# A change to a kernel

A Trainium2 kernel in raw Bass. Each change is traced through the code before it is run; then its result is given, and at the end why.

## The inputs

From the reference program:

~~~python
kernel_name = 'mk_perceiver_d2_seqx_r4_fcc7f2'
~~~

The reference program's inputs, by name, type and shape:

~~~text
x: float32 [32, 64, 256]
ctx_1024: float32 [32, 256, 256]
itok_BxS_0_511: int32 [32, 64]
fside_SxS2_0: float32 [64, 256]
L0_xattn_w_kv_comp: float32 [256, 64]
L0_xattn_w_q_down: float32 [256, 96]
L0_xattn_w_q_up: float32 [96, 1024]
L0_xattn_w_q_rope: float32 [96, 1024]
L0_xattn_w_k_up: float32 [64, 1024]
L0_xattn_w_k_rope: float32 [64, 64]
L0_xattn_w_v_up: float32 [64, 1024]
L0_xattn_w_out: float32 [1024, 256]
L0_attn_W_in: float32 [1024, 256]
L0_attn_conv_w: float32 [512, 4]
L0_attn_conv_b: float32 [512]
L0_attn_W_x: float32 [96, 512]
L0_attn_W_dt: float32 [512, 64]
L0_attn_b_dt: float32 [512]
L0_attn_A_log: float32 [512, 16]
L0_attn_Dp: float32 [512]
L0_attn_W_out: float32 [256, 512]
L0_ffn_gate_w: float32 [64, 256]
L0_ffn_gate_b: float32 [64]
L0_ffn_w1: float32 [64, 176, 256]
L0_ffn_w2: float32 [64, 256, 176]
L0_ffn_w3: float32 [64, 176, 256]
L0_ffn_ws1: float32 [352, 256]
L0_ffn_ws2: float32 [256, 352]
L0_ffn_ws3: float32 [352, 256]
L1_xattn_Wq: float32 [16, 256, 16]
L1_xattn_bq: float32 [16, 16]
L1_xattn_Wk: float32 [16, 256, 16]
L1_xattn_bk: float32 [16, 16]
L1_xattn_Wv: float32 [16, 256, 16]
L1_xattn_bv: float32 [16, 16]
L1_xattn_Wo: float32 [256, 256]
L1_xattn_bo: float32 [256]
L1_attn_Wq: float32 [256, 256]
L1_attn_Wk: float32 [256, 256]
L1_attn_Wv: float32 [256, 256]
L1_attn_Wo: float32 [256, 256]
L1_ffn_w_router: float32 [256, 64]
L1_ffn_b_router: float32 [64]
L1_ffn_we_gate: float32 [64, 256, 128]
L1_ffn_we_up: float32 [64, 256, 128]
L1_ffn_we_down: float32 [64, 128, 256]
L1_ffn_ws_gate: float32 [256, 128]
L1_ffn_ws_up: float32 [256, 128]
L1_ffn_ws_down: float32 [128, 256]
~~~

## The kernel

This version passes the check below. Parts that the changes do not touch are left out, as marked.

~~~python
from contextlib import ExitStack
import numpy as np
import concourse.bass as bass
from concourse import mybir
F32 = mybir.dt.float32
I32 = mybir.dt.int32
U32 = mybir.dt.uint32
ALU = mybir.AluOpType
ACT = mybir.ActivationFunctionType
AX_X = mybir.AxisListType.X
P = 128
B, S, D = 32, 64, 256
# ... lines 13 to 22 left out
DI, NST, DTR, KC = 512, 16, 64, 4
NCH = DI // P
GT = 512
# ... lines 26 to 43 left out
    def sem(self, name, u=0):
        if (name, u) not in self.sems:
            self.sems[name, u] = self.nc.alloc_semaphore(f"{self.name}_{name}{u}")
        return self.sems[name, u]
def bc(ap, shape):
    return ap.broadcast_to(shape)
class LayerNorm:
# ... lines 51 to 93 left out
    def scalar_tile(self, a, p, u, out):
        st = self.st
        a.wait_ge(st.sem("xs_free", u), p + 1)
        carry_waits(a, st.sem("passed_act"))
        a.activation(out, self.psT[:, 0:D].rearrange("p (k n) -> p k n", k=KD), ACT.Copy).then_inc(st.sem("xnT_ready", u), 1)
def pipelined(eng, front, back, n=NT // 2):
    front(0, 0)
    with eng.Fori(0, n - 1) as p:
# ... lines 102 to 108 left out
def in_steps(eng, parts, n, R):
    lag = len(parts) - 1
    def step(p, j, first=0, last=lag):
# ... lines 112 to 118 left out
    with eng.Fori(0, n - 1) as p:
# ... lines 120 to 123 left out
def carry_waits(eng, passed):
    eng.sem_inc(passed, 1)
def stage_mla(nc, e, d):
    st = Stage(nc, "a")
    sb, ps, sem = st.sb, st.ps, st.sem
# ... lines 129 to 131 left out
    with st.ctx:
# ... lines 133 to 179 left out
        with nc.Block() as block:
# ... lines 181 to 227 left out
            def _(a):
                a.wait_ge(sem("prep"), 1)
                for k in range(KD):
                    a.activation(wk[:, k, KVC:W2], psk[:, 0, k * RD:(k + 1) * RD], ACT.Copy).then_inc(sem("prep_copied"), 1)
                for k in range(2):
                    a.activation(wq[:, 8 * k:8 * k + 8, 0:KVC], psk[0:QC, 1 + k, :].rearrange("p (h c) -> p h c", h=8),
                                 ACT.Copy).then_inc(sem("prep_copied"), 1)
                for r in range(4):
                    a.wait_ge(sem("wo_prod"), r + 1)
                    a.activation(wo[:, 2 * r:2 * r + 2, :], psm[:, 0:2, 0:D], ACT.Copy).then_inc(sem("wo_copied"), 1)
                with a.Fori(0, NT // 2) as p:
                    for u in range(2):
                        a.wait_ge(sem("keys_done", u), p + 1)
                        a.wait_ge(sem("tab_stored", u), 16 * p)
                        a.activation(tab[:, u, :, 0:KVC], psk[:, u, :].rearrange("p (j c) -> p j c", j=4)[:, :, 0:KVC],
                                     ACT.Copy).then_inc(sem("nope", u), 1)
                        a.wait_ge(sem("mean_done", u), p + 1)
                        a.wait_ge(sem("mean_stored", u), 16 * p)
                        a.activation(mrow[:, u, :, :].rearrange("p b c -> p (b c)"), psm[0:1, u, 0:2 * W2],
                                     ACT.Copy).then_inc(sem("mean_copied", u), 1)
# ... lines 248 to 300 left out
        with nc.Block() as block:
            @block.gpsimd
            def _(g):
                def front(p, u):
                    g.wait_ge(sem("idxt", u), p + 1)
                    g.wait_ge(sem("o_lat", u), p)
                    carry_waits(g, sem("passed_pool"))
# ... lines 308 to 353 left out
            def _(a):
                def front(p, u):
# ... lines 356 to 359 left out
                    a.activation(qc[:, u, :], ln.psT[0:QC, D:D + P], ACT.Copy).then_inc(sem("qc"), 1)
                    a.wait_ge(sem("q_done"), t + 1)
                    a.wait_ge(sem("scores", u), p)
                    a.activation(q[:, u].rearrange("p h c -> p (h c)"), psk[:, :, :].rearrange("p n c -> p (n c)"), ACT.Copy).then_inc(sem("q", u), 1)
                def back(p, u):
# ... lines 365 to 367 left out
                    a.activation(oT[:, u].rearrange("p n c -> p (n c)"), psm[:, :, :].rearrange("p n c -> p (n c)"), ACT.Copy).then_inc(sem("oT"), 1)
# ... lines 369 to 375 left out
                    ln.vector_tile(v, p, u)
                def back(p, u):
                    t = 2 * p + u
                    v.wait_ge(sem("kg", u), 48 * (p + 1))
                    kk = kg[:, u, :, KVC:W2]
                    v.tensor_tensor(kra[:, u, 0], kk, bc(cosq[:, None, :], [P, LOOK, RD]), ALU.mult).then_inc(sem("kra", u), 1)
                    v.tensor_tensor(kra[:, u, 1, :, 0:hf], kk[:, :, hf:RD], bc(sinq[:, None, 0:hf], [P, LOOK, hf]), ALU.mult).then_inc(sem("kra", u), 1)
                    v.tensor_tensor(kra[:, u, 1, :, hf:RD], kk[:, :, 0:hf], bc(sinq[:, None, hf:RD], [P, LOOK, hf]), ALU.mult).then_inc(sem("kra", u), 1)
                    v.wait_ge(sem("kra", u), 3 * p + 3)
                    v.tensor_tensor(kk, kra[:, u, 0], kra[:, u, 1], ALU.add).then_inc(sem("kr", u), 1)
                    v.wait_ge(sem("kr", u), p + 1)
                    v.wait_ge(sem("q", u), p + 1)
                    for j in range(LOOK - 1):
                        v.tensor_tensor(prod[:, :, :], q[:, u], bc(kg[:, u, j:j + 1, :], [P, H, W2]), ALU.mult).then_inc(sem("prod"), 1)
                        v.wait_ge(sem("prod"), 2 * t + j + 1)
                        v.tensor_reduce(sc[:, u, :, j], prod[:, :, :], AX_X, ALU.add).then_inc(sem("sdot", u), 1)
                        v.wait_ge(sem("sdot", u), 2 * p + j + 1)
                    v.wait_ge(sem("prod2", u), p + 1)
                    v.tensor_reduce(sc[:, u, :, 2], prod2[:, :, :], AX_X, ALU.add).then_inc(sem("prod2_used", u), 1)
                    v.wait_ge(sem("prod2_used", u), p + 1)
                    s3 = sc[:, u, :, 0:LOOK]
                    v.scalar_tensor_tensor(s3, s3, SCALE, bc(seen[:, bass.ds(t, 1), :], [P, H, LOOK]),
                                           ALU.mult, ALU.add).then_inc(sem("scores", u), 1)
                    v.wait_ge(sem("scores", u), p + 1)
                    v.tensor_reduce(mx[:, u, 0, :], s3, AX_X, ALU.max).then_inc(sem("smax", u), 1)
                    v.wait_ge(sem("smax", u), p + 1)
                    v.tensor_tensor(s3, s3, bc(mx[:, u, 0, :, None], [P, H, LOOK]), ALU.subtract).then_inc(sem("shifted", u), 1)
                    v.wait_ge(sem("exp", u), p + 1)
                    v.tensor_reduce(mx[:, u, 1, :], s3, AX_X, ALU.add).then_inc(sem("ssum", u), 1)
                    v.wait_ge(sem("ssum", u), p + 1)
                    v.reciprocal(mx[:, u, 2, :], mx[:, u, 1, :]).then_inc(sem("srec", u), 1)
                    v.wait_ge(sem("srec", u), p + 1)
                    v.tensor_tensor(s3, s3, bc(mx[:, u, 2, :, None], [P, H, LOOK]), ALU.mult).then_inc(sem("probs", u), 1)
                    v.wait_ge(sem("ol", u), 3 * p + 3)
                    v.tensor_tensor(ol[:, u, 0], ol[:, u, 0], ol[:, u, 1], ALU.add).then_inc(sem("osum", u), 1)
                    v.wait_ge(sem("osum", u), p + 1)
                    v.tensor_tensor(ol[:, u, 0], ol[:, u, 0], ol[:, u, 2], ALU.add).then_inc(sem("o_lat", u), 1)
                    v.wait_ge(sem("y_done"), t + 1)
                    v.tensor_tensor(X[:, bass.ds(t, 1), :].rearrange("p o d -> p (o d)"), X[:, bass.ds(t, 1), :].rearrange("p o d -> p (o d)"),
                                    aux[:, 0:D], ALU.add).then_inc(sem("x_added"), 1)
                ln.vector_stats(v)
                pipelined(v, front, back)
def stage_mamba(nc, e, d):
    st = Stage(nc, "b")
    sb, ps, sem = st.sb, st.ps, st.sem
    X, ident = e["X"], e["ident"]
    NB, CQ = GT // S, 2
    NQ = NST // CQ
    HB, DB = 8, 4
    PG, PD = NQ * NCH // HB, NQ * NCH // DB
    LP = S + KC - 1
    with st.ctx:
        win = sb("win", [P, KD, 2 * DI])
        convw, convb = sb("convw", [P, NCH, KC]), sb("convb", [P, NCH])
        wx = sb("wx", [P, NCH, DTR + 2 * NST])
        wdt, bdt = sb("wdt", [DTR, DI]), sb("bdt", [P, NCH])
        A, Dp = sb("A", [P, NCH, NST]), sb("Dp", [P, NCH])
        wout = sb("wout", [P, NCH, D])
        ln = LayerNorm(st, e)
        xnT = sb("xnT", [P, KD, T])
        xcp = sb("xcp", [P, NCH, NB, LP])
        xz = sb("xz", [P, 2, 2 * NCH, GT])
        th = sb("th", [P, NCH, GT])
        delta, dx = sb("delta", [P, 2, NCH, GT]), sb("dx", [P, 2, NCH, GT])
        dbc = sb("dbc", [DTR + 2 * NST, GT])
        bcb = sb("bcb", [P, 2, 2, CQ, GT])
        dA = sb("dA", [P, DB, CQ, GT])
        h = sb("h", [P, HB, CQ, GT])
        yz = sb("yz", [P, NCH, GT])
        psy = ps("psy", [P, NCH, GT])
        psw = ps("psw", [P, 2, GT])
        pso = ps("pso", [P, 512])
        LOADS = [(win[:, :, :], d["b_win"]), (convw[:, :, :], d["b_convw"]), (convb[:, :], d["b_convb"]),
                 (wx[:, :, :], d["b_wx"]), (wdt[:, :], d["b_wdt"]), (bdt[:, :], d["b_bdt"]),
                 (A[:, :, :], d["b_alog"]), (Dp[:, :], d["b_dp"]), (wout[:, :, :], d["b_wout"])]
        W_ALL = 16 * len(LOADS)
        rows = d["bc_rows"]
        PER = (7, 6)
        def buf(t, g):
            v = t[:, bass.ds(g % 2, 1)]
# ... lines 456 to 473 stand in the diff
                for dst, src in LOADS:
                    sp.dma_start(dst, src).then_inc(sem("weights"), 16)
                def load(g, nq, first=False):
                    if nq == 0:
                        sp.wait_ge(sem("rows_stored"), 16 * (g + 1))
                    if not first:
                        last = NCH * (nq - 1) - 1
                        sp.wait_ge(sem("hc", last % HB), PG * g + last // HB + 1)
                    for k in range(2):
                        src = rows[bass.ds(g, 1), k * NST + CQ * nq:k * NST + CQ * nq + CQ, :].rearrange("o n t -> (o n t)")
                        sp.dma_start(bcb[:, nq % 2, k].rearrange("p n t -> p (n t)"), src.partition_broadcast(P)).then_inc(sem("bcast", nq % 2), 16)
                load(0, 0, True)
                load(0, 1, True)
                with sp.Fori(0, NG - 1) as g:
                    for nq in range(2, NQ):
                        load(g, nq)
                    load(g + 1, 0)
                    load(g + 1, 1)
                for nq in range(2, NQ):
                    load(NG - 1, nq)
            @block.tensor
            def _(pe):
                with pe.Fori(0, NT // 2) as p:
                    for u in range(2):
                        ln.tensor_tile(pe, p, u)
                for u in range(2):
                    pe.wait_ge(sem("xnT_ready", u), NT // 2)
                pe.wait_ge(sem("weights"), W_ALL)
                def piece(g, r):
                    if r < 8:
                        wait_bank(pe, "psw_free", g, r, 0)
                        for k in range(KD):
                            mm = pe.matmul(psw[:, r % 2, :], win[:, k, r * P:(r + 1) * P], xnT[:, k, bass.ds(GT * g, GT)],
                                           start=(k == 0), stop=(k == KD - 1))
                        mm.then_inc(sem("psw_ready", r % 2), 1)
                    elif r == 9:
                        pe.wait_ge(sem("silu"), g + 1)
                        wait_bank(pe, "psw_free", g, 8, 0)
                        for c in range(NCH):
                            mm = pe.matmul(psw[0:DTR + 2 * NST, 0, :], wx[:, c, :], buf(xz, g)[:, c, :], start=(c == 0), stop=(c == NCH - 1))
                        mm.then_inc(sem("psw_ready", 0), 1)
                    elif 10 <= r < 14:
                        c = r - 10
                        pe.wait_ge(sem("dbc"), g + 1)
                        wait_bank(pe, "psw_free", g, 9 + c, 0)
                        pe.matmul(psw[:, (9 + c) % 2, :], wdt[:, c * P:(c + 1) * P], dbc[0:DTR, :], start=True, stop=True
                                  ).then_inc(sem("psw_ready", (9 + c) % 2), 1)
                def step(g, i):
                    s, c, nq = i % HB, i % NCH, i // NCH
                    if nq == 0:
                        pe.wait_ge(sem("y", c), g)
                    pe.wait_ge(sem("hc", s), PG * g + i // HB + 1)
                    for j in range(CQ):
                        mm = pe.matmul(psy[:, c, :], ident[:, :], h[:, s, j, :], start=(nq == 0 and j == 0),
                                       stop=(nq == NQ - 1 and j == CQ - 1))
                    mm.then_inc(sem("h_free", s), 1)
                    if i == NQ * NCH - 1:
                        pe.wait_ge(sem("yz"), NCH * (g + 1))
                        for t in range(GT // P):
                            out = [pso, ln.psT][t % 2]
                            pe.wait_ge(sem("x_added", t % 2), 2 * g + t // 2)
# ... lines 535 to 541 stand in the diff
                a.wait_ge(sem("weights"), W_ALL)
                a.activation(A[:, :, :], A[:, :, :], ACT.Exp).then_inc(sem("A_exp"), 1)
                with a.Fori(0, NT // 2) as p:
                    for u in range(2):
                        ln.scalar_tile(a, p, u, xnT[:, :, bass.ds(P * (2 * p + u), P)])
                a.wait_ge(sem("pads"), 2)
                def piece(g, r):
                    if r < 8:
                        wait_bank(a, "psw_ready", g, r, 1)
                        if r < NCH:
                            a.wait_ge(sem("conv", r), g)
                            out = xcp[:, r, :, KC - 1:LP]
                        else:
                            out = buf(xz, g)[:, r, :].rearrange("p (b l) -> p b l", b=NB)
                        carry_waits(a, sem("passed_act"))
                        a.activation(out, psw[:, r % 2, :].rearrange("p (b l) -> p b l", b=NB), ACT.Copy).then_inc(sem("psw_free", r % 2), 1)
# ... lines 558 to 580 stand in the diff
                        a.activation(th[:, c, :], src, ACT.Abs, bias=bdt[:, c:c + 1]).then_inc(sem("psw_free", (9 + c) % 2), 1)
                    elif r == 14:
                        a.wait_ge(sem("psw_free", 0), 7 * g + 7)
                        a.wait_ge(sem("psw_free", 1), 6 * g + 6)
                        a.activation(th[:, :, :], th[:, :, :], ACT.Exp, scale=-1.0).then_inc(sem("sp_exp"), 1)
                        a.wait_ge(sem("sp_exp"), g + 1)
                        a.activation(th[:, :, :], th[:, :, :], ACT.Ln, bias=1.0).then_inc(sem("sp_ln"), 1)
                def step(g, i):
                    s, c, nq = i % DB, i % NCH, i // NCH
                    if i == 0:
                        a.wait_ge(sem("delta"), g + 1)
                        a.wait_ge(sem("A_neg"), 1)
                    a.wait_ge(sem("scan", s), PD * g + i // DB)
                    carry_waits(a, sem("passed_act"))
                    dv = buf(delta, g)[:, c, :].rearrange("p (b l) -> p b l", b=NB)[:, :, 1:S]
                    for j in range(CQ):
                        n = CQ * nq + j
# ... lines 598 to 604 stand in the diff
                g_.memset(dA[:, :, :, :], 0.0).then_inc(sem("pads"), 1)
                g_.memset(xcp[:, :, :, 0:KC - 1], 0.0).then_inc(sem("pads"), 1)
                def piece(g, r):
                    if r == 14:
                        g_.wait_ge(sem("sp_ln"), g + 1)
                        carry_waits(g_, sem("passed_pool"))
                        g_.tensor_tensor(buf(delta, g), buf(delta, g), th[:, :, :], ALU.add).then_inc(sem("delta"), 1)
                        g_.wait_ge(sem("delta"), g + 1)
                        carry_waits(g_, sem("passed_pool"))
                        g_.tensor_tensor(buf(dx, g), buf(delta, g), buf(xz, g)[:, 0:NCH, :], ALU.mult).then_inc(sem("dx"), 1)
                        g_.wait_ge(sem("dx"), g + 1)
                def step(g, i):
                    s, c, nq = i % HB, i % NCH, i // NCH
                    g_.wait_ge(sem("h_free", s), PG * g + i // HB)
                    if c == 0:
# ... lines 620 to 626 stand in the diff
                with v.Fori(0, NT // 2) as p:
                    for u in range(2):
                        ln.vector_tile(v, p, u)
                v.wait_ge(sem("weights"), W_ALL)
                v.wait_ge(sem("A_exp"), 1)
                v.tensor_scalar(A[:, :, :], A[:, :, :], -1.0, None, ALU.mult).then_inc(sem("A_neg"), 1)
                v.wait_ge(sem("pads"), 2)
                def piece(g, r):
                    if r < NCH:
                        wait_bank(v, "psw_free", g, r, 1)
                        acc = buf(xz, g)[:, r, :].rearrange("p (b l) -> p b l", b=NB)
                        v.tensor_scalar(acc, xcp[:, r, :, 0:S], convw[:, r, 0:1], convb[:, r:r + 1], ALU.mult, ALU.add).then_inc(sem("cv", r), 1)
                        for k in range(1, KC):
# ... lines 640 to 650 stand in the diff
                    v.wait_ge(sem("dA", q), PD * g + i // DB + 1)
                    v.wait_ge(sem("bx", s), k + 1)
                    hs = h[:, s].rearrange("p j n -> p (j n)")
                    v.tensor_tensor_scan(hs, dA[:, q].rearrange("p j n -> p (j n)"), hs, 0.0, ALU.mult, ALU.add).then_inc(sem("scan", q), 1)
                    v.wait_ge(sem("scan", q), PD * g + i // DB + 1)
                    v.tensor_tensor(h[:, s], h[:, s], bcb[:, nq % 2, 1], ALU.mult).then_inc(sem("hc", s), 1)
                    if nq == NQ - 1:
                        v.wait_ge(sem("h_free", s), k + 1)
                        if c < 2:
                            v.wait_ge(sem("out", c), 2 * g)
                        v.scalar_tensor_tensor(yz[:, c, :], buf(xz, g)[:, c, :], Dp[:, c:c + 1], psy[:, c, :], ALU.mult, ALU.add).then_inc(sem("y", c), 1)
                        v.wait_ge(sem("y", c), g + 1)
                        v.tensor_tensor(yz[:, c, :], yz[:, c, :], buf(xz, g)[:, NCH + c, :], ALU.mult).then_inc(sem("yz"), 1)
                    if i == NQ * NCH - 1:
                        for t in range(GT // P):
                            out = [pso, ln.psT][t % 2]
# ... lines 667 to 673 stand in the diff
    X, ident = e["X"], e["ident"]
    capped = layer == 0
    K = K0 if capped else K1
    NB_ = E if capped else NB1
    BW, NBW = (IH, 2) if capped else (F1, 1)
    NSB = SB0 if capped else 1
    slot_tok, xn, y = d[f"slot_tok{layer}"], d[f"xn{layer}"], d[f"y{layer}"]
    TR = NB_ // 2 if not capped else E
    NTR = NB_ // TR
    R = 4
    with st.ctx:
        xnT = sb("xnT", [P, KD, T])
        gslot = sb("gslot", [P, NT, K], U32)
        wts = sb("wts", [P, NT, K])
        ebrow = sb("ebrow", [1, NB_], U32)
        r = Stage(nc, f"m{layer}r")
        rs = r.sem
        with r.ctx:
            gw, gb = r.sb("gw", [P, KD, E]), r.sb("gb", [P, E])
            iota, ltri, ones = r.sb("iota", [P, E]), r.sb("ltri", [P, P]), r.sb("ones", [P, P])
            base, iotab = r.sb("base", [P, E]), r.sb("iotab", [P, 2])
            tokid = r.sb("tokid", [P, NT], I32)
            ln = LayerNorm(r, e)
            xts = r.sb("xts", [P, 2, KD, P])
            sc, sel = r.sb("sc", [P, NT, E]), r.sb("sel", [P, NT, E])
            ex = r.sb("ex", [P, NT, E])
            row = r.sb("row", [P, 4, NT])
            top, topi, topf = r.sb("top", [P, NT, 8]), r.sb("topi", [P, NT, 8], U32), r.sb("topf", [P, NT, 8])
            oh, pr = r.sb("oh", [P, NT, K, E]), r.sb("pr", [P, NT, K, E])
            mask = r.sb("mask", [P, NT, E])
            before = r.sb("before", [P, NT + 1, E])
            slotf = r.sb("slotf", [P, NT, K])
            sloti = r.sb("sloti", [P, NT, K], U32)
            ids, idt = r.sb("ids", [P, 2, K], U32), r.sb("idt", [P, 2], I32)
            zero = r.sb("zero", [P, NB_], I32)
            nb = r.sb("nb", [P, 4, E])
            nbi = r.sb("nbi", [P, 2, E], I32)
            ebc = r.sb("ebc", [P, 2])
            ebr = r.sb("ebr", [1, 2, P])
            gt8, gs = r.sb("gt8", [P, NT, NGR, 8]), r.sb("gs", [P, NT, NGR])
            gm = r.sb("gm", [P, NT, NGR])
            psl = r.ps("psl", [P, NT, E])
            psc = r.ps("psc", [P, NT, E])
            pst = r.ps("pst", [P, NT, E])
            LOADS = [(gw[:, :, :], d[f"m{layer}_gw"]), (gb[:, :], d[f"m{layer}_gb"].partition_broadcast(P)),
                     (iota[:, :], d["iota_e"].partition_broadcast(P)), (ltri[:, :], d["ltri"]), (ones[:, :], d["ones"]),
                     (base[:, :], d["slot_base"].partition_broadcast(P)), (iotab[:, :], d["iota_b"]), (tokid[:, :], d["tokid"])]
            W_ALL = 16 * len(LOADS)
            with nc.Block() as block:
                @block.sync
                def _(sp):
                    for dst, src in LOADS:
                        sp.dma_start(dst, src).then_inc(rs("weights"), 16)
                    sp.wait_ge(rs("zero"), 1)
                    sp.dma_start(slot_tok.rearrange("(p n) o -> p (n o)", p=P), zero[:, :]).then_inc(rs("table_clear"), 16)
                    with sp.Fori(0, NT // 2) as p:
                        for u in range(2):
                            sp.wait_ge(rs("xs_ready", u), p + 1)
                            sp.dma_start(xn.rearrange("(t p) d -> t p d", p=P)[2 * p + u], ln.xs[:, u, :]).then_inc(rs("xs_stored", u), 16)
                    for u in range(2):
                        sp.wait_ge(rs("xs_stored", u), 16 * (NT // 2))
                    sp.wait_ge(rs("table_clear"), 16)
                @block.tensor
                def _(pe):
                    pe.wait_ge(rs("weights"), W_ALL)
                    with pe.Fori(0, NT // 2) as p:
                        for u in range(2):
                            t = 2 * p + u
                            ln.tensor_tile(pe, p, u)
                            pe.wait_ge(rs("xts", u), p + 1)
                            pe.wait_ge(rs("logits_out", 1 - u), p + u)
                            for k in range(KD):
                                mm = pe.matmul(psc[:, 8 * u, :], xts[:, u, k, :], gw[:, k, :], start=(k == 0), stop=(k == KD - 1))
                            mm.then_inc(rs("logits", u), 1)
                    pe.wait_ge(rs("mask"), 1)
                    for u in range(2):
                        pe.wait_ge(rs("logits_out", u), NT // 2)
                    for n in range(2):
                        pe.matmul(psl[:, 8 * n:8 * n + 8, :].rearrange("p t e -> p (t e)"), ltri[:, :],
                                  mask[:, 8 * n:8 * n + 8, :].rearrange("p t e -> p (t e)"), start=True, stop=True)
# ... lines 754 to 764 left out
                def _(a):
                    ln.scalar_std(a)
                    with a.Fori(0, NT // 2) as p:
                        for u in range(2):
# ... lines 769 to 771 left out
                            a.activation(xts[:, u], ln.psT[:, 0:D].rearrange("p (k n) -> p k n", k=KD), ACT.Copy).then_inc(rs("xts", u), 1)
                            a.wait_ge(rs("logits", u), p + 1)
                            carry_waits(a, rs("passed_act"))
                            a.activation(sc[:, bass.ds(t, 1), :].rearrange("p o e -> p (o e)"), psc[:, 8 * u, :], ACT.Copy).then_inc(rs("logits_out", u), 1)
# ... lines 776 to 778 left out
                    else:
                        for u in range(2):
                            a.wait_ge(rs("logits_out", u), NT // 2)
                        a.activation(ex[:, :, :], sc[:, :, :], ACT.Exp, scale=-1.0).then_inc(rs("exp"), 1)
                @block.gpsimd
                def _(g):
# ... lines 785 to 788 left out
                    with g.Fori(0, NT // 2) as p:
                        for u in range(2):
                            t = 2 * p + u
                            g.wait_ge(rs("scattered", u), 16 * K * p)
                            carry_waits(g, rs("passed_pool"))
# ... lines 794 to 796 left out
                            carry_waits(g, rs("passed_pool"))
# ... lines 798 to 804 left out
                def _(v):
# ... lines 806 to 812 left out
                    with v.Fori(0, NT // 2) as p:
                        for u in range(2):
                            v.wait_ge(rs("xs_stored", u), 16 * p)
                            carry_waits(v, rs("passed_dve"))
# ... lines 817 to 909 left out
        with x.ctx:
# ... lines 911 to 925 left out
            with nc.Block() as block:
# ... lines 927 to 942 left out
                def _(g):
                    g.wait_ge(xs("tok"), NTR)
                    with g.Fori(0, NR) as p:
                        for j in range(R):
                            g.wait_ge(xs("xb", j), 16 * p)
                            g.wait_ge(xs("xb_used", j), p)
                            carry_waits(g, xs("passed_pool"))
                            g.tensor_copy(tokb[:, j, :], tok[:, bass.ds(R * p + j, 1)]).then_inc(xs("tokb", j), 1)
                            g.wait_ge(xs("tokb", j), p + 1)
                            carry_waits(g, xs("passed_pool"))
# ... lines 953 to 987 left out
                def _(a):
                    def rows(p, j):
# ... lines 990 to 992 left out
                        a.activation(xe[:, u].rearrange("p k n -> p (k n)"), psx[u][:, 0:D], ACT.Copy).then_inc(xs("xe", u), 1)
                    def gate(p, j):
# ... lines 995 to 997 left out
                        a.activation(sg[:, u], psh[u][0:BW, 0], ACT.Silu).then_inc(xs("sg", u), 1)
# ... lines 999 to 1006 left out
                def _(v):
# ... lines 1008 to 1012 left out
                    def gated(p, j):
# ... lines 1014 to 1022 left out
                    in_steps(v, [gated, outputs], NR, R)
        c = Stage(nc, f"m{layer}c")
        cs = c.sem
        with c.ctx:
# ... lines 1027 to 1033 left out
            with nc.Block() as block:
# ... lines 1035 to 1039 left out
                def _(g):
                    with g.Fori(0, NT // 2) as p:
                        for u in range(2):
                            g.wait_ge(cs("yg", u), 16 * K * p)
                            g.wait_ge(cs("yg_used", u), p)
                            carry_waits(g, cs("passed_pool"))
                            g.tensor_copy(gi[:, u, :], gslot[:, bass.ds(2 * p + u, 1), :].rearrange("p o k -> p (o k)")).then_inc(cs("gi", u), 1)
                            g.wait_ge(cs("gi", u), p + 1)
                            carry_waits(g, cs("passed_pool"))
# ... lines 1049 to 1073 left out
                def _(a):
                    with a.Fori(0, NG) as g:
                        for n in range(NSB):
# ... lines 1077 to 1080 left out
                            a.activation(sgs[:, s, :], pgu[s][0:BW, 0, :], ACT.Silu).then_inc(cs("sgs", s), 1)
                @block.vector
                def _(v):
                    with v.Fori(0, NG) as g:
# ... lines 1085 to 1093 left out
                        for t in range(4):
# ... lines 1095 to 1101 left out
                            carry_waits(v, cs("passed_dve"))
                            for k in range(K):
                                ins = v.scalar_tensor_tensor(xt, yg[:, u, k, :], wts[:, bass.ds(4 * g + t, 1), k:k + 1].rearrange("p o k -> p (o k)"),
                                                             xt, ALU.mult, ALU.add)
                                if k < K - 1:
                                    ins.then_inc(cs("acc", u), 1)
                                    v.wait_ge(cs("acc", u), (K - 1) * k_ + k + 1)
                                    carry_waits(v, cs("passed_dve"))
# ... lines 1110 to 1114 left out
def stage_cross(nc, e, d):
    st = Stage(nc, "x")
    sb, ps, sem = st.sb, st.ps, st.sem
# ... lines 1118 to 1120 left out
    with st.ctx:
# ... lines 1122 to 1140 left out
        with q.ctx:
            ln = LayerNorm(q, e)
            pq = [q.ps(f"pq{n}", [P, GT]) for n in range(2)]
            with nc.Block() as block:
# ... lines 1145 to 1164 left out
                def _(a):
# ... lines 1166 to 1170 left out
                    with a.Fori(0, NG) as g:
                        for f in range(F2):
                            a.wait_ge(qs("q_done", f), g + 1)
                            carry_waits(a, qs("passed_act"))
# ... lines 1175 to 1185 left out
        def schedule(eng, start, step, finish):
# ... lines 1187 to 1189 left out
            with eng.Fori(1, NT - 1) as p:
# ... lines 1191 to 1195 left out
        with nc.Block() as block:
# ... lines 1197 to 1205 left out
            def _(g):
                with g.Fori(0, NT) as p:
                    for u in range(2):
                        g.wait_ge(sem("s_done", u), p)
                        carry_waits(g, sem("passed_pool"))
# ... lines 1211 to 1295 left out
            def _(a):
# ... lines 1297 to 1302 left out
                def values(p, u):
                    a.wait_ge(sem("o_done", u), p)
                    a.wait_ge(sem("v_done", u), p + 1)
                    a.activation(val[:, u], psK[:, :, :], ACT.Copy).then_inc(sem("v_out"), 1)
                def exps(p, u):
                    a.wait_ge(sem("nm", u), p + 1)
                    a.wait_ge(sem("rsum", u), p)
                    for hp in range(HP):
                        ins = a.activation(s[:, u, hp, :], s[:, u, hp, :], ACT.Exp, bias=nm[:, u, hp:hp + 1], scale=ISC,
                                           accum_out=sm[:, u, hp:hp + 1])
                    ins.then_inc(sem("exp", u), 1)
                def turned(p, u, h):
                    a.wait_ge(sem("p_turned", 1), 2 * (2 * p + u) + h + 1)
                    a.activation(pT[:, u, 4 * h + 2:4 * h + 4].rearrange("p h t n -> p (h t n)"), psP[1][:, :], ACT.Copy).then_inc(sem("pT", 1), 1)
# ... lines 1317 to 1327 left out
                def step(p, u, joined, ahead):
# ... lines 1329 to 1336 left out
                    elif ahead:
# ... lines 1338 to 1342 left out
            def _(v):
                def scores(p, u, ahead):
# ... lines 1345 to 1348 left out
                    carry_waits(v, sem("passed_dve"))
# ... lines 1350 to 1381 left out
                def finish(p):
                    v.wait_ge(sem("y_done"), p + 1)
                    carry_waits(v, sem("passed_dve"))
# ... lines 1385 to 1387 left out
def stage_self(nc, e, d):
    st = Stage(nc, "s")
    sb, ps, sem = st.sb, st.ps, st.sem
# ... lines 1391 to 1393 left out
    with st.ctx:
# ... lines 1395 to 1402 left out
        with q.ctx:
# ... lines 1404 to 1413 left out
            with nc.Block() as block:
# ... lines 1415 to 1439 left out
                def _(a):
                    ln.scalar_std(a)
                    with a.Fori(0, NT // 2) as p:
                        for u in range(2):
# ... lines 1444 to 1446 left out
                            a.activation(xts[:, u], ln.psT[:, 0:D].rearrange("p (k n) -> p k n", k=KD), ACT.Copy).then_inc(qs("xts", u), 1)
                            a.wait_ge(qs("v_done", u), p + 1)
                            carry_waits(a, qs("passed_act"))
                            a.activation(vall[:, bass.ds(t, 1), :].rearrange("p o d -> p (o d)"), psv[:, 0:D], ACT.Copy).then_inc(qs("v_out", u), 1)
                @block.vector
                def _(v):
# ... lines 1453 to 1457 left out
                    with v.Fori(0, NG) as g:
                        for i, (_, _, out, f) in enumerate(UNITS):
# ... lines 1460 to 1466 left out
                            carry_waits(v, qs("passed_dve"))
# ... lines 1468 to 1478 left out
        def schedule(eng, start, step, finish):
# ... lines 1480 to 1482 left out
            with eng.Fori(1, NP2 - 1) as p:
# ... lines 1484 to 1490 left out
        with nc.Block() as block:
            @block.gpsimd
            def _(g):
                def queries(p, u):
                    t = 2 * p + u
                    g.wait_ge(sem("s_done", u), p)
                    carry_waits(g, sem("passed_pool"))
# ... lines 1498 to 1505 left out
                def step(p, u, joined, ahead):
                    g.wait_ge(sem("o_done", u), p)
                    carry_waits(g, sem("passed_pool"))
# ... lines 1509 to 1576 left out
            def _(a):
                def exps(p, u):
                    a.wait_ge(sem("shifted", u), p + 1)
                    a.activation(s[:, u], s[:, u], ACT.Exp, scale=ISC).then_inc(sem("exp", u), 1)
                def start():
                    exps(0, 0)
                def step(p, u, joined, ahead):
                    a.wait_ge(sem("p_turned", 0), 2 * p + u + 1)
                    a.activation(pT[:, u, 0:4].rearrange("p h n -> p (h n)"), psP[:, 0, :], ACT.Copy).then_inc(sem("pT", 0), 1)
# ... lines 1586 to 1589 left out
                    elif ahead:
                        exps(p + 1, 0)
                def finish(p, u):
# ... lines 1593 to 1595 left out
                    a.activation(oT[:, :, :].rearrange("p f n -> p (f n)"), psP[:, 0, 0:D], ACT.Copy).then_inc(sem("oT"), 1)
                schedule(a, start, step, finish)
            @block.vector
            def _(v):
                def shifted(p, u, ahead):
# ... lines 1601 to 1603 left out
                    carry_waits(v, sem("passed_dve"))
# ... lines 1605 to 1638 left out
                def finish(p, u):
                    t = 2 * p + u
                    v.wait_ge(sem("y_done"), t + 1)
                    carry_waits(v, sem("passed_dve"))
# ... lines 1643 to 1667 left out
def rope_tables(pos, dim, base=10000.0):
    half = dim // 2
    inv = (np.float32(1.0) / np.power(np.float32(base), np.arange(half, dtype=np.float32) / np.float32(half))).astype(np.float32)
# ... lines 1671 to 1763 left out
~~~

## The check

Each version is built for the chip and then run in the instruction-level simulator with its race detector on. The run must end, and the outputs must be finite and agree with the reference within bounds. A version can fail by a data race, a semaphore race, a deadlock, NaN or inf, wrong values, a read of memory that it has not written, or a refusal by the build. The simulator fills memory that was never written with NaN and refuses most reads of bytes that still belong to an earlier tile.

## Change 1, to the kernel above

~~~diff
--- before.py
+++ after.py
@@ -456,18 +456,23 @@
             return v.rearrange("p o c n -> p (o c) n")
         def wait_bank(eng, name, g, r, more):
             eng.wait_ge(sem(name, r % 2), PER[r % 2] * g + r // 2 + more)
-        def interleave(eng, piece, step, pieces):
-            for r in range(pieces):
-                piece(0, r)
+        NP = 15
+        TENSOR_AT = (0, 1, 3, 4, 6, 7, 9, 10, None, 16, 20, 21, 22, 23, None)
+        SCALAR_AT = (3, 4, 6, 7, 9, 10, 12, 13, 14, 18, 23, 24, 25, 26, 27)
+        VECTOR_AT = (4, 5, 8, 9) + (None,) * 11
+        POOL_AT = (None,) * 14 + (31,)
+        def interleave(eng, piece, step, at):
+            for r in range(NP):
+                if at[r] is not None:
+                    piece(0, r)
             with eng.Fori(0, NG - 1) as g:
                 for i in range(NQ * NCH):
                     step(g, i)
-                    for q in range(pieces):
-                        if i == 3 * q // 2:
-                            piece(g + 1, q)
+                    for r in range(NP):
+                        if at[r] == i:
+                            piece(g + 1, r)
             for i in range(NQ * NCH):
                 step(NG - 1, i)
-        NP = 15
         with nc.Block() as block:
             @block.sync
             def _(sp):
@@ -535,7 +540,7 @@
                             for cc in range(NCH):
                                 mm = pe.matmul(out[:, 0:D], yz[:, cc, t * P:(t + 1) * P], wout[:, cc, :], start=(cc == 0), stop=(cc == NCH - 1))
                             mm.then_inc(sem("out", t % 2), 1)
-                interleave(pe, piece, step, NP)
+                interleave(pe, piece, step, TENSOR_AT)
             @block.scalar
             def _(a):
                 ln.scalar_std(a)
@@ -558,23 +563,22 @@
                     elif r == 8:
                         for c in range(NCH):
                             a.wait_ge(sem("conv", c), g + 1)
-                        a.wait_ge(sem("delta"), g)
+                        for c in range(6, 8):
+                            wait_bank(a, "psw_free", g, c, 1)
                         carry_waits(a, sem("passed_act"))
-                        for k in range(2):
-                            a.activation(th[:, :, :], buf(xz, g)[:, NCH * k:NCH * k + NCH, :], ACT.Tanh, scale=0.5).then_inc(sem("tanh"), 1)
-                            a.wait_ge(sem("gated"), 2 * g + k + 1)
-                            carry_waits(a, sem("passed_act"))
-                        a.activation(buf(xz, g), buf(xz, g), ACT.Copy, scale=0.5).then_inc(sem("silu"), 1)
+                        a.activation(buf(xz, g), buf(xz, g), ACT.Silu).then_inc(sem("silu"), 1)
                     elif r == 9:
                         wait_bank(a, "psw_ready", g, 8, 1)
                         a.wait_ge(sem("rows_stored"), 16 * g)
                         a.activation(dbc[:, :], psw[0:DTR + 2 * NST, 0, :], ACT.Copy).then_inc(sem("psw_free", 0), 1)
                         wait_bank(a, "psw_free", g, 8, 1)
-                        a.activation(th[0:1, 0, 0:1], th[0:1, 0, 0:1], ACT.Copy).then_inc(sem("dbc"), 1)
+                        a.sem_inc(sem("dbc"), 1)
                         a.dma_start(rows[bass.ds(g, 1)].rearrange("o n t -> (o n) t"), dbc[DTR:DTR + 2 * NST, :]).then_inc(sem("rows_stored"), 16)
                     elif 10 <= r < 14:
                         c = r - 10
                         wait_bank(a, "psw_ready", g, 9 + c, 1)
+                        if c == 0:
+                            a.wait_ge(sem("delta"), g)
                         src = psw[:, (9 + c) % 2, :]
                         carry_waits(a, sem("passed_act"))
                         a.activation(buf(delta, g)[:, c, :], src, ACT.Relu, bias=bdt[:, c:c + 1])
@@ -598,7 +602,7 @@
                         ins = a.activation(dA[:, s, j, :].rearrange("p (b l) -> p b l", b=NB)[:, :, 1:S], dv, ACT.Exp,
                                            scale=A[:, c, n:n + 1])
                     ins.then_inc(sem("dA", s), 1)
-                interleave(a, piece, step, NP)
+                interleave(a, piece, step, SCALAR_AT)
                 a.wait_ge(sem("rows_stored"), 16 * NG)
             @block.gpsimd
             def _(g_):
@@ -620,7 +624,7 @@
                         g_.wait_ge(sem("bcast", nq % 2), 32 * (NQ // 2 * g + nq // 2 + 1))
                     carry_waits(g_, sem("passed_pool"))
                     g_.tensor_tensor(h[:, s], bc(buf(dx, g)[:, c:c + 1, :], [P, CQ, GT]), bcb[:, nq % 2, 0], ALU.mult).then_inc(sem("bx", s), 1)
-                interleave(g_, piece, step, NP)
+                interleave(g_, piece, step, POOL_AT)
             @block.vector
             def _(v):
                 ln.vector_stats(v)
@@ -640,11 +644,6 @@
                             v.wait_ge(sem("cv", r), 3 * g + k)
                             v.scalar_tensor_tensor(acc, xcp[:, r, :, k:k + S], convw[:, r, k:k + 1], acc, ALU.mult, ALU.add
                                                    ).then_inc(sem("cv" if k < KC - 1 else "conv", r), 1)
-                    elif r == 8:
-                        for k in range(2):
-                            half = buf(xz, g)[:, NCH * k:NCH * k + NCH, :]
-                            v.wait_ge(sem("tanh"), 2 * g + k + 1)
-                            v.scalar_tensor_tensor(half, th[:, :, :], 1.0, half, ALU.add, ALU.mult).then_inc(sem("gated"), 1)
                 def step(g, i):
                     s, q, c, nq = i % HB, i % DB, i % NCH, i // NCH
                     k = PG * g + i // HB
@@ -667,7 +666,7 @@
                             v.wait_ge(sem("out", t % 2), 2 * g + t // 2 + 1)
                             xt = X[:, bass.ds(4 * g + t, 1), :].rearrange("p o d -> p (o d)")
                             v.tensor_tensor(xt, xt, out[:, 0:D], ALU.add).then_inc(sem("x_added", t % 2), 1)
-                interleave(v, piece, step, NP)
+                interleave(v, piece, step, VECTOR_AT)
 def stage_moe(nc, e, d, layer):
     st = Stage(nc, f"m{layer}")
     sb, ps, sem = st.sb, st.ps, st.sem
~~~

### Trace

1. The hunks in order.
- Hunk 1: `interleave` takes a per-engine table `at`; piece r of group g+1 runs after step `at[r]` of group g. `NP = 15` moves up.
- Hunk 2: PE uses `TENSOR_AT`.
- Hunk 3, ACT r == 8: the wait on `delta` goes, waits on `psw_free` for c = 6, 7 come, the Tanh/`gated`/Copy chain becomes one in-place `ACT.Silu` on `buf(xz, g)`. At r == 9 the dummy activation on `th[0:1, 0, 0:1]` becomes `a.sem_inc(sem("dbc"), 1)`. At r == 10 `a.wait_ge(sem("delta"), g)` is added.
- Hunks 4, 5: ACT uses `SCALAR_AT`, Pool `POOL_AT`.
- Hunk 6: DVE's r == 8 piece (`tanh`, `gated`) is removed.
- Hunk 7: DVE uses `VECTOR_AT`.

2. Sizes. NQ = 16/2 = 8, NCH = 4, so steps run i = 0..31. PG = 32/8 = 4, PD = 32/4 = 8, NG = 2048/512 = 4 (from B·S; T is left out). Every table has 15 entries, all at most 31. Is a piece with work skipped by a None? PE has work at r < 8, 9, 10..13; None stands at 8 and 14. ACT has all 15. DVE now has only r < 4. Pool has only r == 14. Each table rises with r, so piece order per engine is kept. Nothing is dropped.

3. `psw` counts. Bank 0 is used at indices 0, 2, 4, 6, 8, 10, 12 (7 per group), bank 1 at 1, 3, 5, 7, 9, 11 (6 per group); this agrees with `PER = (7, 6)`. The diff adds and removes no increment of `psw_ready` or `psw_free`.

4. Silu reads all 8 channels of `buf(xz, g)`. Channels 0..3 are written by DVE, ordered by `a.wait_ge(sem("conv", c), g + 1)`. Channels 4..7 are written by ACT's own Copy at r = 4..7. `wait_bank(a, "psw_free", g, 6, 1)` waits for bank 0 ≥ 7g + 4 (r = 0, 2, 4, 6); c = 7 waits for bank 1 ≥ 6g + 4 (r = 1, 3, 5, 7). For g = 0 both are 4; for g = 3 they are 25 and 22. At that point ACT has issued exactly that many increments, so the values mean all eight copies are complete. The same-engine read after write is closed.

5. Values and legality. The old chain: (tanh(x/2) + 1)·x·0.5 = x·sigmoid(x) = silu(x), on both halves. `ACT.Silu` gives the same function; the Trainium skill, "ScalarE: Activation LUTs", lists Silu, and states that the compiler puts a table load before each activation needing one. The operand is SBUF fp32, 8 × 512 = 4096 elements, under the 64K free limit, with the access pattern of the removed Copy. Silu overwrites only bytes already rewritten by this group's pieces, under the waits of step 4.

6. `a.sem_inc(sem("dbc"), 1)`. The Trainium skill, "PSUM — Partial Sum Buffer", warns that a sequencer-side increment fires when earlier instructions are dispatched, not complete. Can PE then read `dbc` early? The line before is `wait_bank(a, "psw_free", g, 8, 1)`: bank 0 ≥ 7g + 5, the increment attached to the `dbc` Copy itself. A standalone wait on the sequencer blocks the following `sem_inc`. If the wait instead rides on the next instruction, that instruction is now the `sem_inc`; `carry_waits` is exactly this construct, named for carrying waits. Either way the increment follows the Copy's completion. The `dma_start` of `dbc` comes after it on the same sequencer. One increment per group; PE waits g + 1.

7. Removed waits: `delta ≥ g` at r == 8, `gated`, `tanh`.
- `th`: writers are now Abs (r = 10..13), Exp, Ln; the last reader is Pool's add, which increments `delta`. The first write of group g is at c == 0, behind the new `delta ≥ g`. Pool runs piece(g−1, 14) a full iteration earlier, so the wait is met. Closed.
- PE's `wx` matmul reads channels 0..3 after `silu ≥ g + 1`.
- Pool's `dx` reads xz after `sp_ln`, which follows psw_ready ← silu. DVE's steps read xz after `dA` ← `delta` ← `sp_ln`. Both chains pass through Silu's completion.

8. Does the shift expose a buffer reuse? xz of group g+1 overwrites the buffer of g−1.
- ACT r = 4 (after step 9 of g): ACT's step waits `scan[s] ≥ 8g + i//4`; at i = 4..7 it needs DVE's scans of group g. That scan follows DVE's `wait out`, ← PE's `wait yz ≥ 4g`, so all DVE reads of g−1 are complete. PE's and Pool's reads of g−1 precede `delta ≥ g+1` and `bx`.
- DVE r = 0 (after step 4): same chain, plus `bx` ← Pool's `wait dx`.
- - `delta(g+1)` Relu after step 23: its earlier readers are dA Exps of g−1 (complete before those scans) and Pool's in-place add and `dx` of g−1 (via `bx`, `scan`).
- `dx(g+1)` after Pool step 31: Pool's step waits `h_free` of group g, behind `hc` ← `bx`.
- - `dbc(g+1)`: PE's reads in g increment `psw_ready` before the index-8 matmul; the DMA read is covered by `rows_stored ≥ 16(g+1)`.
- `xcp`: `conv[r] ≥ g` stays.
All later placements only lengthen these chains.

9. Deadlock within an iteration. DVE step i needs ACT step i and Pool step i; PE step i needs DVE step i; ACT step i needs DVE step i−4; Pool step i needs PE step i−8; DVE steps 28..31 need PE step i.
- PE r after P_r, ACT r after A_r. ACT r needs PE r: P = 0, 1, 3, 4, 6, 7, 9, 10 against A = 3, 4, 6, 7, 9, 10, 12, 13. PE step 0 needs only DVE step 0, ACT step 0.
- PE r=2 (after 3) needs ACT r0 (after 3), which needs PE r0. PE r4 (6) needs ACT r2 (6); r6 (9) needs ACT r4 (9); r7 (10) needs r5 (10). PE step i needs ACT step i, which precedes the ACT piece at i. No cycle.
- DVE r0 (4) needs ACT r0 (3); r1 (5) ACT r1 (4); r2 (8) ACT r2 (6); r3 (9) ACT r3 (7). ACT r3 needs PE r3 after PE step 4 ← DVE step 4, before DVE r0. Forward only.
- ACT r8 (14) needs `conv` (DVE 9). PE r9 (16) needs silu (14). ACT r9 (18) needs PE r9. PE r10 (20) needs `dbc` (18). PE r12 (22) needs bank 1 freed by ACT r10 (23): ACT step 23 needs DVE step 19 only, ACT r10 needs PE r10; DVE 23 needs ACT step 23 and Pool 23 ← PE 15. PE r13 (23) needs ACT r11 (24): ACT step 24 ← DVE 20, PE r11 done. Both resolve.
- ACT r12, r13 (25, 26) need PE r12, r13: PE step 23 ← DVE 23, available. Pool r14 (31) needs `sp_ln` (27).
- SP: `load(g+1, 0)` needs `rows_stored` from ACT 18. Lines guarding `bcb` are unchanged.
The prologue runs pieces in r order as before; the last group has no pieces.

10. Semaphore ordering. `psw_free` and `psw_ready` alternate per bank between ACT and PE; `dbc`, `silu`, `delta` have one incrementer each. Allocation shrinks by two semaphores; memory is unchanged.

11. Weighing. No cycle, no unwritten read and no change of value were found. The riskiest new access is PE's read of `dbc[0:DTR, :]` behind a sequencer increment, closed by `wait_bank(a, "psw_free", g, 8, 1)` directly before it; next is the write of `th`, closed by the moved `delta` wait. The forecast is a pass, with a data race on `dbc` as the remaining possibility.

Verdict before the run: it passes the check (chance of passing: 80 in 100).

### Result

The version passed the check.

## Why change 1 passed

A near version read memory that it had not written, or went out of bounds:

~~~text
RuntimeError: Attempt to read data for sbuf tensor b_th (id: 69) accessed memory that's potentially conflicting with
  - a_xts (line 41, 
~~~

From that version to this one:

~~~diff
--- before.py
+++ after.py
@@ -573,5 +573,5 @@
                         a.activation(dbc[:, :], psw[0:DTR + 2 * NST, 0, :], ACT.Copy).then_inc(sem("psw_free", 0), 1)
                         wait_bank(a, "psw_free", g, 8, 1)
-                        a.activation(th[0:1, 0, 0:1], th[0:1, 0, 0:1], ACT.Copy).then_inc(sem("dbc"), 1)
+                        a.sem_inc(sem("dbc"), 1)
                         a.dma_start(rows[bass.ds(g, 1)].rearrange("o n t -> (o n) t"), dbc[DTR:DTR + 2 * NST, :]).then_inc(sem("rows_stored"), 16)
                     elif 10 <= r < 14:
~~~

The change could most easily have broken at the first access of `th`. In the original kernel, `a.activation(th[:, :, :], ..., ACT.Tanh, scale=0.5)` at r == 8 wrote all of `th` before the dummy `a.activation(th[0:1, 0, 0:1], th[0:1, 0, 0:1], ACT.Copy)` at r == 9 read one element. Change 1 removes that Tanh. The first write of `th` is then the `ACT.Abs` at r = 10..13.

The near version kept the dummy Copy. In the prologue `piece(0, 9)` runs before `piece(0, 10)`, so it reads `th` bytes nothing had written under that name. The message names this: a read of `b_th` "potentially conflicting with" `a_xts`, a tensor of the earlier stage. The rule is the check's, and the message shows it at work: most reads of bytes still belonging to an earlier tile are refused, this one included. On a chip the stale value would go back into `th` and Abs would then overwrite it, so harm there is unlikely (not run).

This version replaces the Copy with `a.sem_inc(sem("dbc"), 1)`, which reads no memory. The Trainium skill, "PSUM — Partial Sum Buffer", says a sequencer increment is no completion signal. Here `wait_bank(a, "psw_free", g, 8, 1)` precedes it and needs bank 0 ≥ 7g + 5, the count attached to the `dbc` Copy.

The trace in hindsight. Step 6 decided it: the `psw_free` wait at 7g + 5 orders the `dbc` increment. The trace never said that a kept dummy Copy would have read unwritten `th`.

Step 8 holds in "follows DVE's `wait out`, ← PE's `wait yz ≥ 4g`", though it does not say which wait: it is DVE's `out ≥ 2(g−1) + t//2 + 1` at step 31 of g−1. That is 2g for t = 2 and 3, met by group g−1's output matmuls, behind PE's `yz ≥ 4g`.

Step 9 is loose, not false, in "ACT r12, r13 ... PE step 23": the pair needs step 23, but r12 alone needs only step 22. Its "PE step 0 needs only DVE step 0, ACT step 0" leaves out Pool step 0, which DVE step 0 needs through `bx`.

NG = 4 in step 2 rested on left-out lines. The run settles the `dbc` race doubt for the simulator only.

To carry over. When a change removes an instruction that writes a scratch buffer, list every remaining read of that buffer, dummy self-copies used only for signalling included, and find its first writer in the prologue order. When such a dummy becomes a sequencer increment, check that a wait that covers the producer's completion, or an explicit drain, stands between the producer and the increment on that engine.
